# A change to a kernel

A Trainium2 kernel in Tile. Each change is traced through the code before it is run; then its result is given, and at the end why.

## The kernel

This version passes the check below.

~~~python
from contextlib import ExitStack
import concourse.bass as bass
import concourse.tile as tile
from concourse import mybir
from concourse.bass import ds, ts
from concourse.masks import make_identity
from concourse._compat import with_exitstack
F32 = mybir.dt.float32
FR = mybir.dt.float32r
BF = mybir.dt.bfloat16
I32 = mybir.dt.int32
U32 = mybir.dt.uint32
AF = mybir.ActivationFunctionType
ALU = mybir.AluOpType
AX = mybir.AxisListType
PSUM = bass.MemoryType.PSUM
DRAM = bass.MemoryType.DRAM
P = 128
NEG_INF = -1e9
LN_EPS = 1e-5
PRIOR_EPS = 1e-12
LORA_SCALING = 2.0
NV = 6
MV = (1 / 4, -1 / 6, -1 / 6, 1 / 24, 1 / 24, 1.0)
SLOT = {0: 0, 5: 1, 1: 2, 2: 3, 3: 4, 4: 5}
@with_exitstack
def preln_block_kernel(
    ctx: ExitStack,
    tc: tile.TileContext,
    x: bass.AP,
    conv_w: bass.AP,
    wq: bass.AP,
    wk: bass.AP,
    wv: bass.AP,
    wo: bass.AP,
    proj_w: bass.AP,
    proj_b: bass.AP,
    biases: bass.AP,
    w_base: bass.AP,
    b_base: bass.AP,
    lora_a: bass.AP,
    lora_b: bass.AP,
    active: bass.AP,
    causal: bass.AP,
    out: bass.AP,
):
    nc = tc.nc
    N, L, D = x.shape
    C = conv_w.shape[2]
    NDC = D // P
    NCC = C // P
    W, HD = wq.shape
    NWC = W // P
    NHP = HD // P
    DH = 64
    O = w_base.shape[1]
    EA = active.shape[1]
    R = 8
    E = lora_b.shape[0] // R
    RA = R + 1
    ZC = EA * RA
    J = L // 4
    JN = N * J
    TC = 512
    JC = TC // 4
    NB = TC // P
    NCHUNK = N * L // TC
    SCALE = 1.0 / 8.0
    xf = x.rearrange("n l d -> (n l) d")
    of = out.rearrange("n l d -> (n l) d")
    const = ctx.enter_context(tc.tile_pool(name="const", bufs=1))
    small = ctx.enter_context(tc.tile_pool(name="small", bufs=4))
    dram = ctx.enter_context(tc.tile_pool(name="dram", bufs=1, space=DRAM))
    identr = const.tile([P, P], FR, name="identr")
    ident = identr.bitcast(F32)
    mhalf = const.tile([P, 1], F32, name="mhalf")
    nc.gpsimd.memset(mhalf, -0.5)
    peps = const.tile([P, 1], F32, name="peps")
    nc.gpsimd.memset(peps, PRIOR_EPS)
    mask = const.tile([P, P], F32, name="mask")
    bia = const.tile([P, 32], F32, name="bia")
    bq8 = const.tile([P, NHP], F32, name="bq8")
    asel = const.tile([P, EA, NDC * RA + 2], F32, name="asel")
    lbias = const.tile([P, EA], F32, name="lbias")
    mdr = [dram.tile([NCHUNK, P, NV, JC], F32, name=f"mdr{c}") for c in range(NCC)]
    ohd = [dram.tile([NWC, P, 2, TC], F32, name=f"ohd{ch}") for ch in range(NCHUNK)]
    bg = ctx.enter_context(tc.tile_pool(name="bg", bufs=1))
    t2p = ctx.enter_context(tc.tile_pool(name="t2p", bufs=6))
    t4p = ctx.enter_context(tc.tile_pool(name="t4p", bufs=12))
    A4 = NHP + 3
    BIG = max(NDC * N * (2 * J + 1), 2 * NWC * 2 * HD, 4 * 2 * (ZC + O))
    def big(name, shape, dt):
        n = 1
        for k in shape:
            n *= k
        return bg.tile([P, BIG], dt, tag="big", name=name)[:, :n]
    def t2(name):
        return t2p.tile([P, TC], F32, tag="t2", name=name)
    eye = t2("eye")[:, :P]
    make_identity(nc, eye)
    nc.vector.tensor_copy(identr, eye)
    def t4(name, shape, dt=FR):
        return t4p.tile([P, *shape], dt, tag="t4", name=name)
    def split(hi, lo, src, on_pool=False):
        nc.scalar.copy(hi, src)
        eng = nc.gpsimd if on_pool else nc.vector
        return eng.tensor_tensor(lo, src, hi, ALU.subtract)
    def rstd_of(var, n):
        ve = small.tile([P, 1], F32, tag="lnve", name=f"lnve_{n}")
        nc.gpsimd.tensor_scalar(ve, var, LN_EPS, None, ALU.add)
        rs = small.tile([P, 1], F32, tag="lnrs", name=f"lnrs_{n}")
        nc.gpsimd.tensor_tensor(rs, ve, mhalf, ALU.pow)
        return rs
    def stats(src, n):
        st = small.tile([P, 2, 6], F32, tag="lnst", name=f"lnst_{n}")
        for h in range(2):
            nc.vector.bn_stats(st[:, h, :], src[:, ts(h, D // 2)])
        mv = small.tile([P, 2], F32, tag="lnmv", name=f"lnmv_{n}")
        nc.vector.bn_aggr(mv, st.rearrange("p a b -> p (a b)"))
        return mv
    def layernorm(dst, src, n):
        mv = stats(src, n)
        rs = rstd_of(mv[:, 1:2], n)
        nc.vector.tensor_scalar(dst, src, mv[:, 0:1], rs, ALU.subtract, ALU.mult)
    def three(ps, l, r, first, last):
        for i, (a, b) in enumerate(((0, 0), (0, 1), (1, 0))):
            nc.tensor.matmul(ps, l[a], r[b], start=first and i == 0, stop=last and i == 2)
    def wrap_index(dst, src, shape, tag):
        ng = small.tile(shape, I32, tag=tag, name=tag)
        nc.vector.tensor_scalar(ng, src, 0, E, ALU.is_lt, ALU.mult)
        nc.vector.tensor_tensor(dst, src, ng, ALU.add)
        nc.vector.tensor_scalar(dst, dst, 0, E - 1, ALU.max, ALU.min)
    ER = EA * R
    ZK = 3 * ER + 2
    bb = const.tile([P, O], FR, name="bb")
    idx_b = const.tile([3 * ER, 1], I32, name="idx_b")
    row = const.tile([P, 1], I32, name="row")
    row_r = const.tile([P, 1], I32, name="row_r")
    def gather_experts():
        act_a = const.tile([P, EA], I32, name="act_a")
        nc.sync.dma_start(act_a, active.to_broadcast([P, EA]))
        act_b = const.tile([3 * ER, 1], I32, name="act_b")
        for i in range(3):
            nc.sync.dma_start(
                act_b[ts(i, ER), :],
                active.rearrange("o e -> e o")[:, :, None].to_broadcast([EA, R, 1]),
            )
        nc.gpsimd.iota(row, pattern=[[0, 1]], base=0, channel_multiplier=1)
        nc.vector.tensor_scalar(row_r, row, R - 1, None, ALU.bitwise_and)
        idx_a = const.tile([P, EA], I32, name="idx_a")
        wrap_index(idx_a, act_a, [P, EA], "nga")
        nc.vector.tensor_scalar(idx_a, idx_a, P, None, ALU.mult)
        nc.vector.tensor_tensor(idx_a, idx_a, row.to_broadcast([P, EA]), ALU.add)
        wrap_index(idx_b, act_b, [3 * ER, 1], "ngb")
        nc.vector.tensor_scalar(idx_b, idx_b, R, None, ALU.mult)
        nc.vector.tensor_tensor(idx_b, idx_b, row_r[: 3 * ER, :], ALU.add)
        for e in range(EA):
            nc.gpsimd.indirect_dma_start(
                out=asel[:, e, :],
                out_offset=None,
                in_=lora_a,
                in_offset=bass.IndirectOffsetOnAxis(ap=idx_a[:, e : e + 1].bitcast(U32), axis=0),
            )
        nc.scalar.activation(lbias, asel[:, :, NDC * RA + 1], AF.Ln, bias=peps)
        nc.vector.tensor_tensor(lbias, lbias, asel[:, :, NDC * RA], ALU.add)
    def load_bb():
        is_lo = const.tile([ZK, 1], F32, name="is_lo")
        nc.vector.memset(is_lo[: 2 * ER], 0.0)
        nc.vector.memset(is_lo[ts(2, ER)], 1.0)
        nc.vector.tensor_scalar(row_r[ds(3 * ER, 2)], row[ds(3 * ER, 2)], 1, None, ALU.bitwise_and)
        nc.vector.tensor_copy(is_lo[ds(3 * ER, 2)], row_r[ds(3 * ER, 2)])
        sign = const.tile([ZK, 1], F32, name="sign")
        nc.vector.tensor_scalar(sign, is_lo, -2.0, 1.0, ALU.mult, ALU.add)
        raw = t4("braw", (O,), F32)[:ZK]
        nc.gpsimd.indirect_dma_start(
            out=raw[: 3 * ER],
            out_offset=None,
            in_=lora_b,
            in_offset=bass.IndirectOffsetOnAxis(ap=idx_b[:, :].bitcast(U32), axis=0),
        )
        nc.sync.dma_start(raw[3 * ER :], b_base.to_broadcast([2, O]))
        hi = t4("bhi", (O,))[:ZK]
        nc.scalar.copy(hi, raw)
        nc.scalar.mul(hi, hi, sign)
        nc.vector.scalar_tensor_tensor(bb[:ZK], raw, is_lo, hi, ALU.mult, ALU.add)
    right = ctx.enter_context(ExitStack())
    xep = right.enter_context(tc.tile_pool(name="xep", bufs=1, side="right"))
    xo = big("xo", (N, NDC, 2 * J + 1), F32).rearrange("p (n c j) -> p c n j", c=NDC, n=N)
    xe = xep.tile([P, N, NDC, 2 * J + 1], F32, name="xe").rearrange("p n c j -> p c n j")
    for n in range(N):
        nc.gpsimd.memset(xo[:, :, n, 0:1].rearrange("p c x -> p (c x)"), 0.0)
        nc.gpsimd.memset(xe[:, :, n, J : J + 1].rearrange("p c x -> p (c x)"), 0.0)
    home = {3: (xo, 1), 1: (xo, J + 1), 0: (xe, 0), 2: (xe, J + 1)}
    ph1 = ctx.enter_context(ExitStack())
    t3p = ph1.enter_context(tc.tile_pool(name="t3p", bufs=23))
    ps_m = ph1.enter_context(tc.tile_pool(name="ps_m", bufs=6, space=PSUM))
    ps_t = ph1.enter_context(tc.tile_pool(name="ps_t", bufs=2, space=PSUM))
    def t3(name, dt=F32):
        return t3p.tile([P, C], dt, tag="t3", name=name)
    xg = x.rearrange("n (b p r) d -> n b r p d", p=P, r=4)
    xts = {}
    def load_x(r, n, b):
        xt = t4(f"xt_{n}_{b}_{r}", (D,), F32)
        nc.sync.dma_start(xt, xg[n, b, r])
        xts[r, n, b] = xt
    tiles = [
        (r, n, b) for rs in ((3, 1), (0, 2)) for n in range(N) for b in range(L // TC) for r in rs
    ]
    moments = {}
    def ln_stats(i):
        k = "%d_%d_%d" % tiles[i]
        mv = stats(xts[tiles[i]], k)
        rs = rstd_of(mv[:, 1:2], k)
        moments[i] = mv, rs
    def ln_scale(i):
        k = "%d_%d_%d" % tiles[i]
        xt = xts[tiles[i]]
        mv, rs = moments.pop(i)
        if 4 <= i < 8 or (i >= 8 and i % 2 == 0):
            nb = small.tile([P, 1], F32, tag="lnnb", name=f"lnnb_{k}")
            nc.gpsimd.tensor_scalar(nb, mv[:, 0:1], rs, -1.0, ALU.mult, ALU.mult)
            nc.scalar.activation(xt, xt, AF.Identity, bias=nb, scale=rs)
        else:
            nc.vector.tensor_scalar(xt, xt, mv[:, 0:1], rs, ALU.subtract, ALU.mult)
    def ln_transpose(i):
        r, n, b = tiles[i]
        k = f"{n}_{b}_{r}"
        xt = xts.pop(tiles[i])
        dst, off = home[r]
        for h in range(2):
            pt = ps_t.tile([P, 4, P], F32, tag="tr", name=f"tr_{k}_{h}")
            for c in range(4):
                nc.tensor.transpose(pt[:, c, :], xt[:, ts(4 * h + c, P)], ident)
            nc.scalar.copy(dst[:, ts(h, 4), n, ds(off + b * P, P)], pt)
    raws, us, ukeep, vkeep = {}, {}, {}, {}
    def load_g(v, dc):
        raws[v, dc] = []
        for k in {0: (0,), 5: (2,)}.get(v, (0, 1, 2)):
            g = t3(f"g_{v}_{dc}_{k}")
            nc.sync.dma_start(g, conv_w[k, ts(dc, P), :])
            raws[v, dc].append(g)
    def weights(v, dc):
        if v in (0, 5):
            (u,) = raws.pop((v, dc))
        elif v in (1, 3):
            g0, g1, g2 = raws.pop((v, dc))
            if v == 1:
                nc.gpsimd.tensor_tensor(g0, g0, g2, ALU.add)
                nc.vector.tensor_tensor(g2, g0, g1, ALU.subtract)
                nc.vector.tensor_tensor(g0, g0, g1, ALU.add)
            else:
                nc.scalar.mul(g2, g2, 4.0)
                nc.gpsimd.tensor_tensor(g0, g0, g2, ALU.add)
                nc.vector.scalar_tensor_tensor(g2, g1, -2.0, g0, ALU.mult, ALU.add)
                nc.vector.scalar_tensor_tensor(g0, g1, 2.0, g0, ALU.mult, ALU.add)
            u, ukeep[v + 1, dc] = g0, g2
        else:
            u = ukeep.pop((v, dc))
        hl = [t3(f"u{i}_{v}_{dc}", FR) for i in range(2)]
        split(hl[0], hl[1], u, v in (0, 2, 4, 5) and dc % 2 == 1)
        us[v, dc] = hl
    def parts(dc, n):
        o, e = xo[:, dc, n, :], xe[:, dc, n, :]
        return (
            o[:, :, 0:J], e[:, :, 0:J], o[:, :, ds(J + 1, J)],
            e[:, :, ds(J + 1, J)], o[:, :, 1 : J + 1], e[:, :, 1 : J + 1],
        )
    pairs = [(v, n, dc) for v in (0, 5) for n in range(N) for dc in range(0, NDC, 2)]
    begun, vts = {}, {}
    def begin(q):
        v, n, dc = pairs[q]
        i = 0 if v == 0 else 1
        d = parts(ds(dc, 2), n)
        a = t2(f"va_{q}").rearrange("p (c j) -> p c j", c=2)
        nc.vector.scalar_tensor_tensor(a, d[i + 2], -5.0, d[i + 4], ALU.mult, ALU.add)
        nc.vector.scalar_tensor_tensor(a, d[i], 4.0, a, ALU.mult, ALU.add)
        begun[q] = a
    def finish(q):
        vt = t4(f"v_{q}", (2, 2, J))
        ins = split(vt[:, 0], vt[:, 1], begun.pop(q))
        vts[q] = [[vt[:, i, c, :] for i in range(2)] for c in range(2)]
        return ins
    def values_of(v, dc):
        k = f"{v}_{dc}"
        def tmp(name):
            return t2(f"{name}_{k}").rearrange("p (n j) -> p n j", n=N)
        d = parts(dc, slice(None))
        if v in (1, 3):
            if dc % 2 == 0:
                vkeep[v + 1, dc // 2] = t4(f"vkeep_{v}_{dc}", (2, N, J), F32)
            kp = vkeep[v + 1, dc // 2][:, dc % 2]
            a, b = tmp("va"), tmp("vb")
            if v == 1:
                nc.vector.scalar_tensor_tensor(a, d[2], -4.0, d[4], ALU.mult, ALU.add)
                nc.vector.scalar_tensor_tensor(b, d[1], -4.0, d[3], ALU.mult, ALU.add)
                nc.gpsimd.tensor_tensor(kp, a, b, ALU.subtract)
                nc.vector.tensor_tensor(a, a, b, ALU.add)
            else:
                nc.gpsimd.tensor_tensor(a, d[4], d[2], ALU.subtract)
                nc.vector.tensor_tensor(b, d[3], d[1], ALU.subtract)
                nc.vector.scalar_tensor_tensor(kp, b, -2.0, a, ALU.mult, ALU.add)
                nc.vector.scalar_tensor_tensor(a, b, 2.0, a, ALU.mult, ALU.add)
        else:
            a = vkeep[v, dc // 2][:, dc % 2]
        vt = t4(f"v_{k}", (2, N, J))
        split(vt[:, 0], vt[:, 1], a)
        return [vt[:, i].rearrange("p n j -> p (n j)") for i in range(2)]
    def evacuate(v, c, pm):
        st = t2(f"m_{v}_{c}")
        if v == 1:
            nc.scalar.activation(st, pm, AF.Identity, bias=bia[:, 24 + c : 25 + c], scale=MV[v])
        else:
            nc.scalar.activation(st, pm, AF.Copy, scale=MV[v])
        nc.scalar.dma_start(
            mdr[c][:, :, SLOT[v], :].rearrange("h p j -> p h j"),
            st.rearrange("p (h j) -> p h j", h=NCHUNK),
        )
        return st
    def mm(pm, v, dc, c, vt, first, last):
        three(pm, [u[:, ts(c, P)] for u in us[v, dc]], vt, first, last)
    AHEAD = 4
    order = [(v, dc) for v in (1, 2, 3, 4) for dc in range(NDC)]
    made = {}
    def make(i):
        if i < len(order):
            v, dc = order[i]
            weights(v, dc)
            made[v, dc] = values_of(v, dc)
    def load_ahead(i):
        if i < len(order) and order[i][0] in (1, 3):
            load_g(*order[i])
    for t in tiles[:4]:
        load_x(*t)
    nc.gpsimd.dma_start(bia, biases)
    nc.scalar.mul(bq8, bia[:, 0:NHP], SCALE)
    for dc in range(4):
        load_g(0, dc)
        if dc % 2:
            load_x(*tiles[4 + dc // 2])
    for t in tiles[6:8]:
        load_x(*t)
    for dc in range(4, NDC):
        load_g(0, dc)
    for t in tiles[8:12]:
        load_x(*t)
    with tc.manual_schedule(engines={mybir.EngineType.DVE}):
        ln_stats(0)
        for i in range(4):
            if i < 3:
                ln_stats(i + 1)
            else:
                weights(0, 0)
            ln_scale(i)
            ln_transpose(i)
        ln_stats(4)
        begin(0)
        begin(1)
        first = finish(0)
    with tc.issue_after(first.ins):
        for q in range(-2, len(pairs)):
            if q + 2 < len(pairs):
                v, n, dc = pairs[q + 2]
                if n == 0:
                    for d in (dc, dc + 1):
                        if (v, d) not in us:
                            weights(v, d)
                if q + 2 > 1:
                    begin(q + 2)
                if q + 2 > 0:
                    finish(q + 2)
            t = q + 6
            if t < len(tiles):
                if t > 4:
                    ln_stats(t)
                ln_scale(t)
                ln_transpose(t)
            if q < 0:
                continue
            v, n, dc = pairs[q]
            if (n, dc) == (0, 0):
                pms = [ps_m.tile([P, JN], F32, tag="m", name=f"pm_{v}_{c}") for c in range(NCC)]
            for i in range(2):
                for c in range(NCC):
                    mm(
                        pms[c][:, ts(n, J)], v, dc + i, c, vts[q][i],
                        dc + i == 0, dc + i == NDC - 1,
                    )
            if q < 4:
                load_g(5, dc)
                load_g(5, dc + 1)
            elif q < 8:
                load_x(*tiles[12 + dc // 2])
            elif q < 12:
                load_ahead(dc // 2)
            else:
                make(dc // 2)
            if (n, dc) == (1, NDC - 2):
                for c in range(NCC):
                    evacuate(v, c, pms[c])
    for i in range(AHEAD + 1):
        load_ahead(AHEAD + i)
    for i, (v, dc) in enumerate(order[: 3 * NDC]):
        make(i + AHEAD)
        load_ahead(i + 2 * AHEAD + 1)
        if dc == 0:
            pms = [ps_m.tile([P, JN], F32, tag="m", name=f"pm_{v}_{c}") for c in range(NCC)]
        vt = made.pop((v, dc))
        for c in range(NCC):
            mm(pms[c], v, dc, c, vt, dc == 0, dc == NDC - 1)
        if dc == NDC - 1:
            for c in range(NCC):
                evacuate(v, c, pms[c])
    right.close()
    wrp = right.enter_context(tc.tile_pool(name="wrp", bufs=1, side="right", reuse_waits="tile"))
    wqk = big("wqk", (2, 2, NWC, HD), FR).rearrange("p (q h c f) -> p q h c f", q=2, h=2, c=NWC)
    WR = max(2 * NWC * HD, 2 * 2 * (ZC + O))
    def wr(tag, name):
        return wrp.tile([P, WR], FR, tag=tag, name=name)
    wvt = wr("wr0", "wvt")[:, : 2 * NWC * HD].rearrange("p (h c f) -> p h c f", h=2, c=NWC)
    wot = wr("wr1", "wot")[:, : 2 * NHP * W].rearrange("p (h c f) -> p h c f", h=2, c=NHP)
    def load_split(dst, src, n):
        k, f = dst.shape[2:]
        per = max(1, 512 // f)
        for i in range(0, k, per):
            for a in range(0, f, 512):
                w = min(f, 512)
                raw = t3(f"raw_{n}_{i}_{a}")[:, : per * w].rearrange("p (c f) -> p c f", c=per)
                nc.sync.dma_start(
                    raw, src.rearrange("(c p) f -> p c f", p=P)[:, ds(i, per), ds(a, w)]
                )
                split(dst[:, 0, ds(i, per), ds(a, w)], dst[:, 1, ds(i, per), ds(a, w)], raw)
    load_split(wqk[:, 0], wq, "wq")
    load_split(wqk[:, 1], wk, "wk")
    nc.sync.dma_start(mask, causal)
    gather_experts()
    pms = [ps_m.tile([P, JN], F32, tag="m", name=f"pm_4_{c}") for c in range(NCC)]
    for dc in range(NDC // 2):
        make(3 * NDC + dc + AHEAD)
        for c in range(NCC):
            mm(pms[c], 4, dc, c, made[4, dc], dc == 0, False)
    ys, ms = {}, {}
    def tokens(ch, c, pool_tile, last=None):
        k = f"{ch}_{c}"
        if (ch, c) not in ms:
            m = pool_tile(f"ml_{k}").rearrange("p (v j) -> p v j", v=NV)
            nv = NV - 1 if ch == 0 else NV
            nc.sync.dma_start(m[:, :nv], mdr[c][ch, :, :nv])
            ms[ch, c] = m
            if ch == 0:
                return
        m = ms.pop((ch, c))
        pq = t2(f"pq_{k}").rearrange("p (a b j) -> p a b j", a=2, b=2)
        if last is None:
            m1, m2 = m[:, 2:6:2, :], m[:, 3:6:2, :]
            nc.vector.tensor_tensor(pq[:, 0], m1, m2, ALU.add)
            nc.vector.tensor_tensor(pq[:, 1], m1, m2, ALU.subtract)
        else:
            nc.vector.tensor_tensor(pq[:, 0, 0], m[:, 2], m[:, 3], ALU.add)
            nc.vector.tensor_tensor(pq[:, 1, 0], m[:, 2], m[:, 3], ALU.subtract)
            nc.vector.tensor_tensor(pq[:, 0, 1], m[:, 4], last, ALU.add)
            nc.vector.tensor_tensor(pq[:, 1, 1], m[:, 4], last, ALU.subtract)
        y = t2(f"y_{k}").rearrange("p (b r j) -> p b r j", b=NB, r=4)
        def blk(ap):
            return ap.rearrange("p (b j) -> p b j", b=NB)
        p1, p2, q1, q2 = (blk(pq[:, i, j]) for i in range(2) for j in range(2))
        nc.vector.tensor_tensor(y[:, :, 0, :], p1, p2, ALU.add)
        nc.vector.scalar_tensor_tensor(y[:, :, 1, :], q2, 2.0, q1, ALU.mult, ALU.add)
        nc.vector.scalar_tensor_tensor(y[:, :, 2, :], p2, 4.0, p1, ALU.mult, ALU.add)
        nc.vector.scalar_tensor_tensor(y[:, :, 3, :], q2, 8.0, q1, ALU.mult, ALU.add)
        y03 = y[:, :, 0:4:3, :].rearrange("p b r j -> p r b j")
        nc.vector.tensor_tensor(
            y03, y03, m[:, 0:2, :].rearrange("p r (b j) -> p r b j", b=NB), ALU.add
        )
        yt = t4(f"yt_{k}", (2, TC))
        yf = y.rearrange("p b r j -> p (b r j)")
        split(yt[:, 0], yt[:, 1], yf)
        ys[ch, c] = yt
    for c in range(NCC):
        tokens(0, c, t3)
    load_split(wvt, wv, "wv")
    load_split(wot, wo, "wo")
    load_bb()
    for c in range(NCC):
        for dc in range(NDC // 2, NDC):
            mm(pms[c], 4, dc, c, made[4, dc], False, dc == NDC - 1)
        st = evacuate(4, c, pms[c])
        tokens(0, c, t3, st[:, :JC])
    ph1.close()
    ap_ = ctx.enter_context(tc.tile_pool(name="att", bufs=2, reuse_waits="tile"))
    ps_b = ctx.enter_context(tc.tile_pool(name="ps_b", bufs=4, space=PSUM, reuse_waits="tile"))
    ps_s = ctx.enter_context(tc.tile_pool(name="ps_s", bufs=4, space=PSUM, reuse_waits="tile"))
    def ml(name):
        return ap_.tile([P, NV * JC], F32, tag="ml", name=name)
    def a4(name, shape, dt=F32):
        return ap_.tile([P, *shape], dt, tag="a4", name=name, bufs=A4)
    vhs, ps, oTs = {}, {}, {}
    def values(ch, g):
        vh = ap_.tile([P, NB, 512], F32, tag="vh", name=f"vh_{ch}_{g}")
        for b in range(NB):
            pv = ps_b.tile([P, 512], F32, tag="mm", name=f"pv_{ch}_{g}_{b}")
            for wc in range(NWC):
                yt = ys[ch, 2 * NWC + wc]
                three(
                    pv,
                    [yt[:, i, ts(b, P)] for i in range(2)],
                    [wvt[:, i, wc, ts(g, 512)] for i in range(2)],
                    wc == 0, wc == NWC - 1,
                )
            if b % 2 == 0:
                nc.vector.tensor_copy(vh[:, b, :], pv)
            else:
                nc.scalar.copy(vh[:, b, :], pv)
        vhs[g] = vh
    def queries_keys(ch, hp):
        res = []
        for q, (b_ap, sc) in enumerate(((bq8, SCALE), (bia[:, NHP : 2 * NHP], 1.0))):
            pq = ps_b.tile([P, TC], F32, tag="mm", name=f"pq_{ch}_{hp}_{q}")
            for wc in range(NWC):
                yt = ys[ch, q * NWC + wc]
                three(
                    pq,
                    [wqk[:, q, i, wc, ts(hp, P)] for i in range(2)],
                    [yt[:, i] for i in range(2)],
                    wc == 0, wc == NWC - 1,
                )
            qh = t2(f"qk_{ch}_{hp}_{q}")
            nc.scalar.activation(qh, pq, AF.Identity, bias=b_ap[:, hp : hp + 1], scale=sc)
            res.append(qh)
        return res
    def scores(ch, hp, qh, kh):
        s = [ps_s.tile([P, NB, P], F32, tag="tr", name=f"s_{ch}_{hp}_{j}") for j in range(2)]
        for j in range(2):
            for b in range(NB):
                nc.tensor.matmul(
                    s[j][:, b, :],
                    qh[ts(j, DH), ts(b, P)],
                    kh[ts(j, DH), ts(b, P)],
                    start=True,
                    stop=True,
                )
        p = a4(f"p_{ch}_{hp}", (2 * NB, P))
        for j in range(2):
            nc.vector.tensor_tensor(
                p[:, ts(j, NB), :], s[j], mask[:, None, :].to_broadcast([P, NB, P]), ALU.add
            )
        nmx = small.tile([P, 2 * NB], F32, tag="nmx", name=f"nmx_{ch}_{hp}")
        nc.vector.tensor_reduce(nmx, p, AX.X, ALU.max, negate=True)
        sm = small.tile([P, 2 * NB], F32, tag="sm", name=f"sm_{ch}_{hp}")
        for i in range(2 * NB):
            nc.scalar.activation(
                p[:, i, :],
                p[:, i, :],
                AF.Exp,
                bias=nmx[:, i : i + 1],
                accum_out=sm[:, i : i + 1],
            )
        rs = small.tile([P, 2 * NB], F32, tag="rs", name=f"rs_{ch}_{hp}")
        nc.vector.reciprocal(rs, sm)
        nc.gpsimd.tensor_tensor(
            p, p, rs[:, :, None].to_broadcast([P, 2 * NB, P]), ALU.mult
        )
        ps[ch, hp] = p
    def transpose_p(ch, hp):
        p = ps.pop((ch, hp))
        pT = a4(f"pT_{ch}_{hp}", (2, TC))
        for j in range(2):
            pt = ps_s.tile([P, TC], F32, tag="tr", name=f"pt_{ch}_{hp}_{j}")
            for b in range(NB):
                nc.tensor.transpose(pt[:, ts(b, P)], p[:, j * NB + b, :], ident)
            if j == 0:
                nc.vector.tensor_copy(pT[:, j, :], pt)
            else:
                nc.scalar.copy(pT[:, j, :], pt)
        return pT
    def attend(ch, hp, vh, pT):
        po = ps_b.tile([P, TC], F32, tag="mm", name=f"po_{ch}_{hp}")
        for b in range(NB):
            for j in range(2):
                nc.tensor.matmul(
                    po[ts(j, DH), ts(b, P)],
                    vh[:, b, ds((hp % 4) * P + j * DH, DH)],
                    pT[:, j, ts(b, P)],
                    start=True,
                    stop=True,
                )
        oT = a4(f"oT_{ch}_{hp}", (2, TC), FR)
        bv = bia[:, 2 * NHP + hp : 2 * NHP + hp + 1]
        nc.scalar.activation(oT[:, 0], po, AF.Identity, bias=bv)
        nc.vector.scalar_tensor_tensor(oT[:, 1], po, bv, oT[:, 0], ALU.add, ALU.subtract)
        oTs[hp] = oT
    pws, oht = {}, {}
    def out_proj(ch, h0, h1):
        for wc in range(NWC):
            if h0 == 0:
                pws[wc] = ps_b.tile([P, TC], F32, tag="mm", name=f"pw_{ch}_{wc}")
            for hp in range(h0, h1):
                three(
                    pws[wc],
                    [wot[:, i, hp, ts(wc, P)] for i in range(2)],
                    [oTs[hp][:, i] for i in range(2)],
                    hp == 0, hp == NHP - 1,
                )
            if h1 < NHP:
                continue
            pw = pws.pop(wc)
            oh = t4(f"oh_{ch}_{wc}", (2, TC))
            bo = bia[:, 30 + wc : 31 + wc]
            nc.scalar.activation(oh[:, 0], pw, AF.Identity, bias=bo)
            nc.vector.scalar_tensor_tensor(oh[:, 1], pw, bo, oh[:, 0], ALU.add, ALU.subtract)
            if ch < NCHUNK - 2:
                nc.sync.dma_start(ohd[ch][wc], oh.bitcast(F32))
            else:
                oht[ch, wc] = oh
    pwt = {}
    def load_pw():
        for wc in range(NWC):
            if wc == 1:
                pwt["b"] = t4("projb", (D,), F32)
                nc.sync.dma_start(pwt["b"], proj_b.to_broadcast([P, D]))
            pwt[wc] = [t4(f"pw{i}_{wc}", (D,)) for i in range(2)]
            for h in range(D // TC):
                raw = t2(f"raw_pw_{wc}_{h}")
                nc.sync.dma_start(raw, proj_w[ts(wc, P), ts(h, TC)])
                split(*(t[:, ts(h, TC)] for t in pwt[wc]), raw)
    wb = []
    def split_wb(t, k):
        t = t.rearrange("p (h c f) -> p h c f", h=2, c=k)
        for c in range(k):
            dc = len(wb)
            for h in range(O // TC):
                raw = t2(f"raw_wb_{dc}_{h}")
                nc.sync.dma_start(raw, w_base[ts(dc, P), ts(h, TC)])
                w = ds(ZC + h * TC, TC)
                split(t[:, 0, c, w], t[:, 1, c, w], raw, dc % 2 == 1)
            za = asel[:, :, ds(dc * RA, RA)]
            split(
                t[:, 0, c, :ZC].rearrange("p (e r) -> p e r", e=EA),
                t[:, 1, c, :ZC].rearrange("p (e r) -> p e r", e=EA),
                za,
            )
            wb.append([t[:, h, c, :] for h in range(2)])
    xr_of = xf.rearrange("(g j r) d -> g r j d", j=32, r=4)
    or_of = of.rearrange("(g j r) d -> g r j d", j=32, r=4)
    res, xTs = {}, {}
    def load_oh(ch):
        for wc in range(NWC):
            oht[ch, wc] = t4(f"oht_{ch}_{wc}", (2, TC))
            nc.sync.dma_start(oht[ch, wc].bitcast(F32), ohd[ch][wc])
    def load_xr(g):
        res[g] = a4(f"xr_{g}", (D,))
        nc.sync.dma_start(res[g], xr_of[g])
    def residual(g):
        ch, b = g // NB, g % NB
        xr = res[g]
        nc.gpsimd.tensor_tensor(xr, xr, pwt["b"], ALU.add)
        for h in range(D // 512):
            pp = ps_s.tile([P, 512], F32, tag="tr", name=f"pp_{g}_{h}")
            for wc in range(NWC):
                three(
                    pp,
                    [oht[ch, wc][:, i, ts(b, P)] for i in range(2)],
                    [pwt[wc][i][:, ts(h, 512)] for i in range(2)],
                    wc == 0, wc == NWC - 1,
                )
            nc.vector.tensor_tensor(xr[:, ts(h, 512)], pp, xr[:, ts(h, 512)], ALU.add)
        xn = a4(f"xn_{g}", (D,))
        layernorm(xn, xr, f"b{g}")
        res[g] = (xr, xn)
    def transpose_x(g):
        xn = res[g][1]
        xT = [a4(f"xT{i}_{g}", (NDC, P), FR) for i in range(2)]
        for h in range(2):
            pt = ps_s.tile([P, 4, P], F32, tag="tr", name=f"trx_{g}_{h}")
            for c in range(4):
                nc.tensor.transpose(pt[:, c, :], xn[:, ts(4 * h + c, P)], ident)
            split(xT[0][:, ts(h, 4), :], xT[1][:, ts(h, 4), :], pt)
        xTs[g] = xT
    cuts = [(0, 354), (354, 708), (708, ZC + O)]
    last_cuts = [(0, 402), (402, 804), (804, ZC + O)]
    def gate(g, pz):
        lg = small.tile([P, EA], F32, tag="lg", name=f"lg_{g}")
        nc.vector.tensor_tensor(lg, pz[:, :, R], lbias, ALU.add)
        nm = small.tile([P, 1], F32, tag="nm", name=f"nm_{g}")
        nc.vector.tensor_reduce(nm, lg, AX.X, ALU.max, negate=True)
        al = small.tile([P, EA], F32, tag="al", name=f"al_{g}")
        asum = small.tile([P, 1], F32, tag="asum", name=f"asum_{g}")
        nc.scalar.activation(al, lg, AF.Exp, bias=nm, accum_out=asum)
        ar = small.tile([P, 1], F32, tag="ar", name=f"ar_{g}")
        nc.vector.reciprocal(ar, asum)
        a2 = small.tile([P, EA], F32, tag="a2", name=f"a2_{g}")
        nc.vector.tensor_scalar(a2, al, ar, LORA_SCALING, ALU.mult, ALU.mult)
        zs = small.tile([P, ER], F32, tag="zs", name=f"zs_{g}")
        nc.vector.tensor_tensor(
            zs.rearrange("p (e r) -> p e r", r=R),
            pz[:, :, 0:R],
            a2[:, :, None].to_broadcast([P, EA, R]),
            ALU.mult,
        )
        zr = small.tile([P, ZK], FR, tag="zr", name=f"zr_{g}")
        nc.vector.memset(zr[:, 3 * ER :].bitcast(F32), 1.0)
        nc.vector.tensor_copy(zr[:, ts(0, ER)], zs)
        nc.vector.tensor_tensor(zr[:, ts(1, ER)], zs, zr[:, ts(0, ER)], ALU.subtract)
        nc.vector.tensor_copy(zr[:, ts(2, ER)], zs)
        return zr
    def ffn(g, last):
        x2 = res.pop(g)[0]
        xT = xTs.pop(g)
        def add_lora(zT, py, a, b):
            nc.tensor.matmul(
                py, zT, bb[:ZK, a:b], start=False, stop=True, skip_group_check=a == 0
            )
            nc.vector.tensor_tensor(x2[:, a:b], py, x2[:, a:b], ALU.add)
            if last:
                nc.sync.dma_start(or_of[g][:, :, a:b], x2[:, a:b])
        def lora():
            pzt = ps_s.tile([ZK, P], FR, tag="tr", name=f"pzt_{g}")
            nc.tensor.transpose(pzt, zr, identr)
            zT = small.tile([ZK, P], FR, tag="zT", name=f"zT_{g}", bufs=2)
            nc.scalar.copy(zT, pzt)
            return zT
        pys = []
        for k, (a, b) in enumerate(last_cuts if last else cuts):
            py = ps_b.tile([P, b - a], F32, tag="mm", name=f"py_{g}_{k}")
            for dc in range(NDC):
                if last and k == 2 and dc == 0:
                    zT = lora()
                if last and k == 2 and dc == 3:
                    while pys:
                        add_lora(zT, *pys.pop(0))
                three(
                    py,
                    [xT[i][:, dc, :] for i in range(2)],
                    [wb[dc][i][:, a:b] for i in range(2)],
                    dc == 0, k == 0 and dc == NDC - 1,
                )
            if k == 0:
                zr = gate(g, py[:, :ZC].rearrange("p (e r) -> p e r", e=EA))
                py, a = py[:, ZC:], ZC
            pys.append((py, a - ZC, b - ZC))
        if not last:
            zT = lora()
        while pys:
            add_lora(zT, *pys.pop(0))
        if not last:
            nc.sync.dma_start(or_of[g], x2)
    gs = [ch * NB + b for ch in (2, 3, 0, 1) for b in range(NB)]
    SKEW = 2
    steps = [(ch, hp) for ch in range(NCHUNK) for hp in range(NHP)]
    last = len(steps)
    qks = {0: queries_keys(*steps[0])}
    for i in range(last + SKEW):
        if i + 1 < last:
            qks[i + 1] = queries_keys(*steps[i + 1])
        pT = None
        if i >= SKEW:
            pT = transpose_p(*steps[i - SKEW])
        if i < last:
            ch, hp = steps[i]
            scores(ch, hp, *qks.pop(i))
            if ch + 1 < NCHUNK and 1 <= hp <= NCC:
                tokens(ch + 1, hp - 1, ml)
        if i >= SKEW:
            pch, php = steps[i - SKEW]
            if php % 4 == 0:
                values(pch, php // 4)
            attend(pch, php, vhs[php // 4], pT)
            if pch < NCHUNK - 1:
                if php == NHP - 1:
                    out_proj(pch, 0, NHP)
            elif php >= 3:
                out_proj(pch, 0 if php == 3 else php, php + 1)
        if i == last - 6:
            load_pw()
        if i == last - 4:
            for g in gs[:3]:
                load_xr(g)
        if i == last:
            residual(gs[0])
        if i == last + 1:
            transpose_x(gs[0])
            residual(gs[1])
        if i == last - 2:
            split_wb(big("wb0", (2, 4, ZC + O), FR), 4)
        if i == last - 1:
            split_wb(wr("wr0", "wb1")[:, : 4 * (ZC + O)], 2)
    split_wb(wr("wr1", "wb2")[:, : 4 * (ZC + O)], 2)
    for i, g in enumerate(gs):
        if i % NB == 0 and i // NB < 2:
            load_oh(i // NB)
        if i + 1 < len(gs):
            transpose_x(gs[i + 1])
        if i + 2 < len(gs):
            if i + 3 < len(gs):
                load_xr(gs[i + 3])
            residual(gs[i + 2])
        if i + 1 < len(gs):
            ffn(g, False)
    with tc.manual_schedule(engines={mybir.EngineType.PE}):
        ffn(gs[-1], True)
def kernel(**inputs):
    import numpy as np
    import concourse.bacc as bacc
    from concourse.bass_utils import run_bass_kernel_spmd
    a = {k: np.asarray(v) for k, v in inputs.items()}
    at = {k[len("L0_attn_"):]: v for k, v in a.items() if k.startswith("L0_attn_")}
    ff = {k[len("L0_ffn_"):]: v for k, v in a.items() if k.startswith("L0_ffn_")}
    dm = at["conv_w"].shape[1]
    ndc = dm // P
    w, h, dh = at["wq"].shape
    e, r, _ = ff["lora_A"].shape
    o = ff["W_base"].shape[0]
    def column(v):
        return v.reshape(-1, P).T
    la = np.concatenate(
        [
            ff["lora_A"].reshape(e, r, ndc, P).transpose(0, 3, 2, 1),
            ff["router_W"].reshape(e, ndc, P).transpose(0, 2, 1)[..., None],
        ],
        axis=-1,
    ).reshape(e, P, ndc * (r + 1))
    per_expert = np.stack([ff["router_b"], ff["domain_prior"]], axis=-1)
    la = np.concatenate([la, np.broadcast_to(per_expert[:, None, :], (e, P, 2))], axis=-1)
    at_row = 4 * (np.arange(P) % 32) + np.arange(P) // 32
    causal = np.where(at_row[:, None] >= at_row[None, :], 0.0, NEG_INF).astype(np.float32)
    arrays = {
        "x": at["inputs"],
        "conv_w": at["conv_w"],
        "wq": at["wq"].reshape(w, h * dh),
        "wk": at["wk"].reshape(w, h * dh),
        "wv": at["wv"].reshape(w, h * dh),
        "wo": at["wo"].reshape(h * dh, w),
        "proj_w": at["proj_w"],
        "proj_b": at["proj_b"].reshape(1, -1),
        "biases": np.concatenate(
            [column(at[k]) for k in ("bq", "bk", "bv", "conv_b", "bo")], axis=1
        ),
        "w_base": ff["W_base"].T,
        "b_base": ff["b_base"].reshape(1, -1),
        "lora_a": la.reshape(e * P, -1),
        "lora_b": ff["lora_B"].transpose(0, 2, 1).reshape(e * r, o),
        "active": ff["active"].reshape(1, -1),
        "causal": causal,
    }
    arrays = {f"in_{k}": np.ascontiguousarray(v) for k, v in arrays.items()}
    nc = bacc.Bacc("TRN2", target_bir_lowering=False, num_devices=1)
    args = [
        nc.dram_tensor(k, v.shape, mybir.dt.from_np(v.dtype), kind="ExternalInput").ap()
        for k, v in arrays.items()
    ]
    shape = at["inputs"].shape[:2] + (o,)
    args.append(nc.dram_tensor("out_0", shape, F32, kind="ExternalOutput").ap())
    with tile.TileContext(nc, schedule_with_timeline_sim=True) as tc:
        preln_block_kernel(tc, *args)
    r = run_bass_kernel_spmd(nc, [arrays], core_ids=[0])
    return r.results[0]["out_0"]
~~~

## The check

Each version is built for the chip and then run in the instruction-level simulator with its race detector on. The run must end, and the outputs must be finite and agree with the reference within bounds. A version can fail by a data race, a semaphore race, a deadlock, NaN or inf, wrong values, a read of memory that it has not written, or a refusal by the build. The simulator fills memory that was never written with NaN and refuses most reads of bytes that still belong to an earlier tile. Tile gives a tile its slot at its first write; tiles of one tag take their slots in the order in which the code first writes them, while other ready work may be reordered; a deadlock over slots is found when the kernel is built. The race detector takes semaphore waits and drains, with what follows from them, as order. Queue order serves between TensorE's matmuls and transposes, except in the row-tile case below; on another engine it does not order a compute instruction's write after an earlier compute instruction's read, whatever the distance. It also counts as data races, when nothing orders them, two engines on one PSUM bank and 32-partition quadrant, reads included; two matmuls from different row tiles of one tiling mode into one bank and quadrant; and two Pool instructions in which different Q7 cores both read or both write the same 16 partitions, the cores being counted from each operand's start partition. A wait on an engine's compute instruction covers its earlier compute instructions. Most reads of SBUF or PSUM bytes last written under another tensor's name are refused, padding included.

## Change 1, to the kernel above

~~~diff
--- before.py
+++ after.py
@@ -105,6 +105,9 @@
         nc.scalar.copy(hi, src)
         eng = nc.gpsimd if on_pool else nc.vector
         return eng.tensor_tensor(lo, src, hi, ALU.subtract)
+    def split_dve(hi, lo, src):
+        nc.scalar.copy(hi, src)
+        return nc.vector.tensor_tensor(lo, src, hi, ALU.subtract)
     def rstd_of(var, n):
         ve = small.tile([P, 1], F32, tag="lnve", name=f"lnve_{n}")
         nc.gpsimd.tensor_scalar(ve, var, LN_EPS, None, ALU.add)
@@ -185,18 +188,19 @@
         nc.vector.scalar_tensor_tensor(bb[:ZK], raw, is_lo, hi, ALU.mult, ALU.add)
     right = ctx.enter_context(ExitStack())
     xep = right.enter_context(tc.tile_pool(name="xep", bufs=1, side="right"))
-    xo = big("xo", (N, NDC, 2 * J + 1), F32).rearrange("p (n c j) -> p c n j", c=NDC, n=N)
-    xe = xep.tile([P, N, NDC, 2 * J + 1], F32, name="xe").rearrange("p n c j -> p c n j")
+    xo = big("xo", (NDC, N, 2 * J + 1), F32).rearrange("p (c n j) -> p c n j", c=NDC, n=N)
+    xe = xep.tile([P, NDC, N, 2 * J + 1], F32, name="xe")
     for n in range(N):
         nc.gpsimd.memset(xo[:, :, n, 0:1].rearrange("p c x -> p (c x)"), 0.0)
         nc.gpsimd.memset(xe[:, :, n, J : J + 1].rearrange("p c x -> p (c x)"), 0.0)
     home = {3: (xo, 1), 1: (xo, J + 1), 0: (xe, 0), 2: (xe, J + 1)}
     ph1 = ctx.enter_context(ExitStack())
     t3p = ph1.enter_context(tc.tile_pool(name="t3p", bufs=23))
-    ps_m = ph1.enter_context(tc.tile_pool(name="ps_m", bufs=6, space=PSUM))
-    ps_t = ph1.enter_context(tc.tile_pool(name="ps_t", bufs=2, space=PSUM))
+    ps_m = ph1.enter_context(tc.tile_pool(name="ps_m", bufs=8, space=PSUM))
     def t3(name, dt=F32):
         return t3p.tile([P, C], dt, tag="t3", name=name)
+    def bank(name):
+        return ps_m.tile([P, JN], F32, tag="m", name=name)
     xg = x.rearrange("n (b p r) d -> n b r p d", p=P, r=4)
     xts = {}
     def load_x(r, n, b):
@@ -209,26 +213,42 @@
     moments = {}
     def ln_stats(i):
         k = "%d_%d_%d" % tiles[i]
-        mv = stats(xts[tiles[i]], k)
-        rs = rstd_of(mv[:, 1:2], k)
-        moments[i] = mv, rs
+        xt = xts[tiles[i]]
+        if i % 2 == 0:
+            mv = stats(xt, k)
+            rs = rstd_of(mv[:, 1:2], k)
+            mean = mv[:, 0:1]
+        else:
+            junk = t4(f"junk_{k}", (D,), F32)
+            sx = small.tile([P, 1], F32, tag="lnsx", name=f"lnsx_{k}")
+            nc.scalar.activation(junk, xt, AF.Copy, accum_out=sx)
+            nm = small.tile([P, 1], F32, tag="lnnm", name=f"lnnm_{k}")
+            nc.gpsimd.tensor_scalar(nm, sx, -1.0 / D, None, ALU.mult)
+            sq = small.tile([P, 1], F32, tag="lnsq", name=f"lnsq_{k}")
+            nc.scalar.activation(junk, xt, AF.Square, bias=nm, accum_out=sq)
+            va = small.tile([P, 1], F32, tag="lnva", name=f"lnva_{k}")
+            nc.gpsimd.tensor_scalar(va, sq, 1.0 / D, None, ALU.mult)
+            rs = rstd_of(va, k)
+            mean = small.tile([P, 1], F32, tag="lnme", name=f"lnme_{k}")
+            nc.gpsimd.tensor_scalar(mean, nm, -1.0, None, ALU.mult)
+        moments[i] = mean, rs
     def ln_scale(i):
         k = "%d_%d_%d" % tiles[i]
         xt = xts[tiles[i]]
-        mv, rs = moments.pop(i)
-        if 4 <= i < 8 or (i >= 8 and i % 2 == 0):
+        mean, rs = moments.pop(i)
+        if i < 4 and i % 2 == 0:
+            nc.vector.tensor_scalar(xt, xt, mean, rs, ALU.subtract, ALU.mult)
+        else:
             nb = small.tile([P, 1], F32, tag="lnnb", name=f"lnnb_{k}")
-            nc.gpsimd.tensor_scalar(nb, mv[:, 0:1], rs, -1.0, ALU.mult, ALU.mult)
+            nc.gpsimd.tensor_scalar(nb, mean, rs, -1.0, ALU.mult, ALU.mult)
             nc.scalar.activation(xt, xt, AF.Identity, bias=nb, scale=rs)
-        else:
-            nc.vector.tensor_scalar(xt, xt, mv[:, 0:1], rs, ALU.subtract, ALU.mult)
     def ln_transpose(i):
         r, n, b = tiles[i]
         k = f"{n}_{b}_{r}"
         xt = xts.pop(tiles[i])
         dst, off = home[r]
         for h in range(2):
-            pt = ps_t.tile([P, 4, P], F32, tag="tr", name=f"tr_{k}_{h}")
+            pt = bank(f"tr_{k}_{h}").rearrange("p (c j) -> p c j", c=4)
             for c in range(4):
                 nc.tensor.transpose(pt[:, c, :], xt[:, ts(4 * h + c, P)], ident)
             nc.scalar.copy(dst[:, ts(h, 4), n, ds(off + b * P, P)], pt)
@@ -245,66 +265,71 @@
         elif v in (1, 3):
             g0, g1, g2 = raws.pop((v, dc))
             if v == 1:
-                nc.gpsimd.tensor_tensor(g0, g0, g2, ALU.add)
+                nc.vector.tensor_tensor(g0, g0, g2, ALU.add)
                 nc.vector.tensor_tensor(g2, g0, g1, ALU.subtract)
                 nc.vector.tensor_tensor(g0, g0, g1, ALU.add)
             else:
-                nc.scalar.mul(g2, g2, 4.0)
-                nc.gpsimd.tensor_tensor(g0, g0, g2, ALU.add)
+                nc.vector.scalar_tensor_tensor(g0, g2, 4.0, g0, ALU.mult, ALU.add)
                 nc.vector.scalar_tensor_tensor(g2, g1, -2.0, g0, ALU.mult, ALU.add)
                 nc.vector.scalar_tensor_tensor(g0, g1, 2.0, g0, ALU.mult, ALU.add)
             u, ukeep[v + 1, dc] = g0, g2
         else:
             u = ukeep.pop((v, dc))
         hl = [t3(f"u{i}_{v}_{dc}", FR) for i in range(2)]
-        split(hl[0], hl[1], u, v in (0, 2, 4, 5) and dc % 2 == 1)
+        split_dve(hl[0], hl[1], u)
         us[v, dc] = hl
     def parts(dc, n):
-        o, e = xo[:, dc, n, :], xe[:, dc, n, :]
+        o, e = (
+            t[:, dc, n, :] if isinstance(n, int) else t[:, dc].rearrange("p c n j -> p (c n) j")
+            for t in (xo, xe)
+        )
         return (
             o[:, :, 0:J], e[:, :, 0:J], o[:, :, ds(J + 1, J)],
             e[:, :, ds(J + 1, J)], o[:, :, 1 : J + 1], e[:, :, 1 : J + 1],
         )
-    pairs = [(v, n, dc) for v in (0, 5) for n in range(N) for dc in range(0, NDC, 2)]
+    def ends(d, i, a):
+        nc.vector.scalar_tensor_tensor(a, d[i + 2], -5.0, d[i + 4], ALU.mult, ALU.add)
+        nc.vector.scalar_tensor_tensor(a, d[i], 4.0, a, ALU.mult, ALU.add)
+    first_units = [(0, 0, 2), (0, 2, 2), (0, 4, 4), (1, 0, 4), (1, 4, 4)]
     begun, vts = {}, {}
     def begin(q):
-        v, n, dc = pairs[q]
-        i = 0 if v == 0 else 1
-        d = parts(ds(dc, 2), n)
-        a = t2(f"va_{q}").rearrange("p (c j) -> p c j", c=2)
-        nc.vector.scalar_tensor_tensor(a, d[i + 2], -5.0, d[i + 4], ALU.mult, ALU.add)
-        nc.vector.scalar_tensor_tensor(a, d[i], 4.0, a, ALU.mult, ALU.add)
+        n, dc, k = first_units[q]
+        a = t4(f"va_0_{q}", (4, J), F32)[:, :k]
+        ends(parts(ds(dc, k), n), 0, a)
         begun[q] = a
     def finish(q):
-        vt = t4(f"v_{q}", (2, 2, J))
-        ins = split(vt[:, 0], vt[:, 1], begun.pop(q))
-        vts[q] = [[vt[:, i, c, :] for i in range(2)] for c in range(2)]
+        n, dc, k = first_units[q]
+        hl = [t4(f"v{i}_0_{q}", (4, J))[:, :k] for i in range(2)]
+        ins = split_dve(hl[0], hl[1], begun.pop(q))
+        for c in range(k):
+            vts[n, dc + c] = [h[:, c] for h in hl]
         return ins
     def values_of(v, dc):
         k = f"{v}_{dc}"
         def tmp(name):
-            return t2(f"{name}_{k}").rearrange("p (n j) -> p n j", n=N)
-        d = parts(dc, slice(None))
-        if v in (1, 3):
-            if dc % 2 == 0:
-                vkeep[v + 1, dc // 2] = t4(f"vkeep_{v}_{dc}", (2, N, J), F32)
-            kp = vkeep[v + 1, dc // 2][:, dc % 2]
+            return t4(f"{name}_{k}", (2 * N, J), F32)
+        d = parts(ds(dc, 2), None)
+        if v == 5:
+            a = tmp("va")
+            ends(d, 1, a)
+        elif v in (1, 3):
+            kp = vkeep[v + 1, dc] = tmp("vkeep")
             a, b = tmp("va"), tmp("vb")
             if v == 1:
                 nc.vector.scalar_tensor_tensor(a, d[2], -4.0, d[4], ALU.mult, ALU.add)
                 nc.vector.scalar_tensor_tensor(b, d[1], -4.0, d[3], ALU.mult, ALU.add)
-                nc.gpsimd.tensor_tensor(kp, a, b, ALU.subtract)
+                nc.vector.tensor_tensor(kp, a, b, ALU.subtract)
                 nc.vector.tensor_tensor(a, a, b, ALU.add)
             else:
-                nc.gpsimd.tensor_tensor(a, d[4], d[2], ALU.subtract)
+                nc.vector.tensor_tensor(a, d[4], d[2], ALU.subtract)
                 nc.vector.tensor_tensor(b, d[3], d[1], ALU.subtract)
                 nc.vector.scalar_tensor_tensor(kp, b, -2.0, a, ALU.mult, ALU.add)
                 nc.vector.scalar_tensor_tensor(a, b, 2.0, a, ALU.mult, ALU.add)
         else:
-            a = vkeep[v, dc // 2][:, dc % 2]
-        vt = t4(f"v_{k}", (2, N, J))
-        split(vt[:, 0], vt[:, 1], a)
-        return [vt[:, i].rearrange("p n j -> p (n j)") for i in range(2)]
+            a = vkeep.pop((v, dc))
+        hl = [t4(f"v{i}_{k}", (2 * N, J)) for i in range(2)]
+        split_dve(hl[0], hl[1], a)
+        return [[h[:, ts(c, N)].rearrange("p n j -> p (n j)") for h in hl] for c in range(2)]
     def evacuate(v, c, pm):
         st = t2(f"m_{v}_{c}")
         if v == 1:
@@ -318,17 +343,19 @@
         return st
     def mm(pm, v, dc, c, vt, first, last):
         three(pm, [u[:, ts(c, P)] for u in us[v, dc]], vt, first, last)
-    AHEAD = 4
-    order = [(v, dc) for v in (1, 2, 3, 4) for dc in range(NDC)]
+    order = [(v, dc) for v in (5, 1, 2, 3, 4) for dc in range(0, NDC, 2)]
     made = {}
     def make(i):
         if i < len(order):
             v, dc = order[i]
             weights(v, dc)
-            made[v, dc] = values_of(v, dc)
+            weights(v, dc + 1)
+            made[v, dc], made[v, dc + 1] = values_of(v, dc)
     def load_ahead(i):
-        if i < len(order) and order[i][0] in (1, 3):
-            load_g(*order[i])
+        if i < len(order) and order[i][0] in (5, 1, 3):
+            v, dc = order[i]
+            load_g(v, dc)
+            load_g(v, dc + 1)
     for t in tiles[:4]:
         load_x(*t)
     nc.gpsimd.dma_start(bia, biases)
@@ -341,7 +368,7 @@
         load_x(*t)
     for dc in range(4, NDC):
         load_g(0, dc)
-    for t in tiles[8:12]:
+    for t in tiles[8:10]:
         load_x(*t)
     with tc.manual_schedule(engines={mybir.EngineType.DVE}):
         ln_stats(0)
@@ -352,62 +379,64 @@
                 weights(0, 0)
             ln_scale(i)
             ln_transpose(i)
-        ln_stats(4)
         begin(0)
         begin(1)
         first = finish(0)
+    AHEAD = 2
     with tc.issue_after(first.ins):
-        for q in range(-2, len(pairs)):
-            if q + 2 < len(pairs):
-                v, n, dc = pairs[q + 2]
-                if n == 0:
-                    for d in (dc, dc + 1):
-                        if (v, d) not in us:
-                            weights(v, d)
-                if q + 2 > 1:
-                    begin(q + 2)
-                if q + 2 > 0:
-                    finish(q + 2)
-            t = q + 6
-            if t < len(tiles):
-                if t > 4:
-                    ln_stats(t)
-                ln_scale(t)
-                ln_transpose(t)
-            if q < 0:
-                continue
-            v, n, dc = pairs[q]
-            if (n, dc) == (0, 0):
-                pms = [ps_m.tile([P, JN], F32, tag="m", name=f"pm_{v}_{c}") for c in range(NCC)]
-            for i in range(2):
+        weights(0, 1)
+        finish(1)
+        for dc in (2, 3):
+            weights(0, dc)
+        begin(2)
+        finish(2)
+        todo = list(range(4, len(tiles)))
+        def normalize(k):
+            for i in todo[:k]:
+                ln_stats(i)
+                ln_scale(i)
+                ln_transpose(i)
+            del todo[:k]
+        pms = [bank(f"pm_0_{c}") for c in range(NCC)]
+        for q, (n, dc, k) in enumerate(first_units):
+            if q < 2:
+                normalize(2)
+                for d in (4 + 2 * q, 5 + 2 * q):
+                    weights(0, d)
+                if q == 1:
+                    begin(3)
+                    finish(3)
+            elif q == 2:
+                begin(4)
+                finish(4)
+            if q >= 1:
+                normalize(2)
+            for i in range(dc, dc + k):
                 for c in range(NCC):
-                    mm(
-                        pms[c][:, ts(n, J)], v, dc + i, c, vts[q][i],
-                        dc + i == 0, dc + i == NDC - 1,
-                    )
-            if q < 4:
-                load_g(5, dc)
-                load_g(5, dc + 1)
-            elif q < 8:
-                load_x(*tiles[12 + dc // 2])
-            elif q < 12:
-                load_ahead(dc // 2)
+                    mm(pms[c][:, ts(n, J)], 0, i, c, vts[n, i], i == 0, i == NDC - 1)
+            if q == 0:
+                load_ahead(0)
+                for t in tiles[10:12]:
+                    load_x(*t)
+            elif q == 1:
+                for t in tiles[12:16]:
+                    load_x(*t)
             else:
-                make(dc // 2)
-            if (n, dc) == (1, NDC - 2):
-                for c in range(NCC):
-                    evacuate(v, c, pms[c])
-    for i in range(AHEAD + 1):
-        load_ahead(AHEAD + i)
-    for i, (v, dc) in enumerate(order[: 3 * NDC]):
+                load_ahead(q - 1)
+            if q >= 3:
+                make(q - 3)
+        for c in range(NCC):
+            evacuate(0, c, pms[c])
+    for i, (v, dc) in enumerate(order[: 4 * NDC // 2]):
+        load_ahead(i + AHEAD + 2)
         make(i + AHEAD)
-        load_ahead(i + 2 * AHEAD + 1)
         if dc == 0:
-            pms = [ps_m.tile([P, JN], F32, tag="m", name=f"pm_{v}_{c}") for c in range(NCC)]
-        vt = made.pop((v, dc))
-        for c in range(NCC):
-            mm(pms[c], v, dc, c, vt, dc == 0, dc == NDC - 1)
-        if dc == NDC - 1:
+            pms = [bank(f"pm_{v}_{c}") for c in range(NCC)]
+        for d in (dc, dc + 1):
+            vt = made.pop((v, d))
+            for c in range(NCC):
+                mm(pms[c], v, d, c, vt, d == 0, d == NDC - 1)
+        if dc == NDC - 2:
             for c in range(NCC):
                 evacuate(v, c, pms[c])
     right.close()
@@ -433,9 +462,10 @@
     load_split(wqk[:, 1], wk, "wk")
     nc.sync.dma_start(mask, causal)
     gather_experts()
-    pms = [ps_m.tile([P, JN], F32, tag="m", name=f"pm_4_{c}") for c in range(NCC)]
+    pms = [bank(f"pm_4_{c}") for c in range(NCC)]
     for dc in range(NDC // 2):
-        make(3 * NDC + dc + AHEAD)
+        if dc % 2 == 0:
+            make(len(order) - NDC // 2 + dc // 2 + AHEAD)
         for c in range(NCC):
             mm(pms[c], 4, dc, c, made[4, dc], dc == 0, False)
     ys, ms = {}, {}
~~~

### Trace

1. Diff in order.
- `split_dve`: ACT copy for the high part, DVE subtract for the low part.
- `xo`, `xe`: order becomes (c, n, j); byte count unchanged.
- `ps_m` grows from 6 to 8 banks and `ps_t` goes; transposes and accumulators share tag "m".
- `ln_stats`: odd tiles use ACT sums, a `junk` tile in tag "t4" and five new `small` tags.
- `ln_scale`: only tiles 0 and 2 on DVE, the rest on ACT.
- `weights`: additions move from Pool to DVE.
- `parts`, `ends`, `first_units`, `begin`, `finish`, `values_of`: v=0 goes by units; v=5 goes through `values_of`, for both n and two dc at once; temporaries move from "t2" to "t4".
- `order` gains v=5 and steps by two dc; `make` and `load_ahead` follow.
- Loads: `tiles[8:10]` first, 10 to 15 inside the loop.
- First loop rewritten with `normalize`, then the main loop and the v=4 half loop.

2. Shapes. The bias columns (24 for conv_b, 30 for bo) give NHP=8, NCC=6, NWC=2. `gs` over chunks 0 to 3 gives NCHUNK=4, and the old evacuation at `(1, NDC - 2)` gives N=2. So L=1024, J=256, JN=512, D=1024, NDC=8, C=768. ER=32 from the partition starts 64 and 96, so EA=4 and ZC=36.

3. Space: do five new small tags fit? t3 is 23*3072=70656, t4 12*4096=49152, t2 6*2048=12288, big 8480*4=33920, const about 6816, small before about 5376. The larger right side is wrp, 2*4240*4=33920. The sum is 212128. Five tags of four 32-byte slots add 640, making 212768. The Trainium skill's SBUF page leaves about 208 KiB, 212992 bytes. It fits, with little to spare, under that padding.

4. The layout change: is merging c and n in `parts` legal? In (c, n, j) order, c steps 1026 and n steps 513, so `"p c n j -> p (c n) j"` merges into one step of 513. For an integer n, `t[:, dc, n, :]` gives [P, k, 513]. Both match the `[P, k, J]` and `[P, 4, J]` destinations. The memsets still cover column 0 of `xo` and column J of `xe` for each c and n.

5. New statistics. Is the odd path right? `sx` is the row sum, `nm = -sx/D`, `Square` with bias `nm` sums squared deviations, `va = sq/D`, and `mean = -nm`. The accumulator outputs are F32 [P,1] in SBUF. Pool reads only SBUF. `ln_scale` then uses bias -mean*rs. The values agree with bn_aggr.

6. Tag "m" slots. Tiles 0 to 3 write eight transpose banks, each freed after its ACT copy. Tiles 4 and 5 come before the first `mm` of q=0, which first writes the six `pm_0` banks. Two banks then remain for transposes of tiles 6 to 15, two per tile. For v=5, at least four of the six new banks wait for `evacuate(0, c, ...)`, which precedes them. No cycle. One bank holds 512 F32, and `pm` has its n=0 and n=1 halves in separate columns; does the start of n=1 disturb n=0? The n=0 group (units 0 to 2) is finished before unit 3 starts, and per the skill's PSUM page `first_mm` clears bits and not data. The sums stand.

7. Tag "t4" slots. First writes run: xt 0 to 9 (10), junk 1, junk 3 (12), va_0_0, va_0_1, v0 and v1 of unit 0. Tiles 0 to 3 and both junks are free by then. After `finish(1)` the live ones are xt 4 to 9 and four value tiles, 10. `begin(2)` makes 11, v0 of unit 2 makes 12, and v1 of unit 2 needs a thirteenth. Does that lock? Tile 4 is even, so `ln_stats(4)`, its ACT scale and its transposes need no t4 slot; that ready work may go first and frees xt 4. Then va_0_2 frees a slot for junk 5. No cycle follows.

8. Tag "t3" at the first `make`. Sixteen u tiles of v=0 plus g5 pairs from `load_ahead(0)`, `load_ahead(1)`, `load_ahead(2)` make 22 of 23. `weights(5, 0)` wants two more. Unit 3's matmuls stand before it in code and are the last readers of u_0 for dc 0 to 3, so slots come free.

9. Order of tiles against readers, v=0. `tiles` is `(3,1)` for n=0 (0 to 3), n=1 (4 to 7), then `(0,2)` for n=0 (8 to 11), n=1 (12 to 15). Unit 0 reads `xo` for n=0: tiles 0 to 3, written. `begin(3)` reads `xo` for n=1: q=0 normalizes 4 and 5, q=1 first normalizes 6 and 7, then `begin(3)`. Written. `begin(4)` at q=2 likewise.

10. Order of tiles against readers, v=5. The loop by hand: q=0 runs `normalize(2)` once, tiles 4, 5. q=1 runs it twice, tiles 6, 7, then 8, 9 through `if q >= 1`. q=2: 10, 11. q=3: 12, 13. q=4: 14, 15. Now `if q >= 3: make(q - 3)`: at q=3 `make(0)` runs with `order[0] = (5, 0)`. It calls `values_of(5, 0)`, with `d = parts(ds(dc, 2), None)`, both n. `ends(d, 1, a)` reads d[3], d[5] and d[1]: `e[:, :, ds(J + 1, J)]`, `e[:, :, 1 : J + 1]`, `e[:, :, 0:J]`.

11. Who wrote those bytes by then? For n=1, columns 0 to 127 come from tile 12 (r=0, b=0) and 257 to 384 from tile 13 (r=2, b=0). Columns 128 to 255 come from tile 14 (r=0, b=1) and 385 to 512 from tile 15 (r=2, b=1), by `nc.scalar.copy(dst[:, ts(h, 4), n, ds(off + b * P, P)], pt)`. Tiles 14 and 15 are normalized only at q=4, after `make(0)` in the code. The memset covers column 256 alone.

12. Can reordering save it? Dependencies come from the traced accesses. `make(0)` reads `xe` before the later copies write it, so the copies of 14 and 15 that write dc 0 and 1 gain a write-after-read edge on it and must come later on every schedule. `xe` is the first tile of its right-hand pool, so those bytes hold the simulator's NaN fill. `make(1)` at q=4 follows tiles 14 and 15 and is sound; only dc 0 and 1 of v=5 are hit.

13. Remaining places. The main loop runs i=0 to 15 and makes items 2 to 17; the half loop makes 18 and 19, ending at 20 items, `(4, 6)`. `load_ahead(i + 4)` follows `load_ahead(0)` to `load_ahead(3)`, so each pair loads once. `vkeep` is popped by v=2 and v=4. Nothing further fails here.

14. Weighing. The one certain fault is the read at q=3 of `xe` for n=1, b=1, before any instruction writes it. It should be met as a read of memory never written; a report as NaN on the way is the near alternative, since the same bytes carry the fill into v=5's products.

Verdict before the run: it reads memory that it has not written, or goes out of bounds (chance of passing: 4 in 100).

### Result

The version read memory that it had not written, or went out of bounds.

~~~text
RuntimeError: Attempt to read data for sbuf tensor xe_106 (id: 20) accessed memory that's partially uninitialized
~~~

## Why change 1 failed

Another version passed the same check. Against the failing version:

~~~diff
--- before.py
+++ after.py
@@ -399,18 +399,22 @@
             del todo[:k]
         pms = [bank(f"pm_0_{c}") for c in range(NCC)]
         for q, (n, dc, k) in enumerate(first_units):
-            if q < 2:
+            if q == 0:
                 normalize(2)
-                for d in (4 + 2 * q, 5 + 2 * q):
+                for d in (4, 5):
                     weights(0, d)
-                if q == 1:
-                    begin(3)
-                    finish(3)
+            elif q == 1:
+                normalize(2)
+                for d in (6, 7):
+                    weights(0, d)
+                begin(3)
+                finish(3)
             elif q == 2:
                 begin(4)
                 finish(4)
-            if q >= 1:
-                normalize(2)
+                normalize(4)
+            elif q == 3:
+                normalize(4)
             for i in range(dc, dc + k):
                 for c in range(NCC):
                     mm(pms[c][:, ts(n, J)], 0, i, c, vts[n, i], i == 0, i == NDC - 1)
~~~

The rule is in the message: a read of `xe` reached bytes never written. The code orders it so.

Tiles 4 and 5 are normalized at q=0 and 6 to 9 at q=1, where both `if q < 2:` and `if q >= 1:` fire. Tiles 10, 11 follow at q=2 and 12, 13 at q=3, before `make(q - 3)` runs `make(0)` for `order[0]`, (5, 0).

`values_of(5, 0)` takes `parts(ds(dc, 2), None)`, both sequences. The first instruction of `ends(d, 1, a)` reads d[3] and d[5]: `e[:, :, ds(J + 1, J)]` and `e[:, :, 1 : J + 1]`. For n=1, columns 385 to 512 come from tile 15 and 128 to 255 from tile 14, normalized only at q=4. Traced first, the read waits for no copy of tiles 14 and 15; those copies must wait for it. The message names `xe` but no instruction; v=0 reads only `xo`, and `make(0)` holds the only reads of `xe` that the code places before tiles 14 and 15, so the read is this one in `ends`.

The repair's `normalize(4)` at q=2 and q=3 puts tiles 12 to 15 before `make(0)`, a cure. The starting kernel had v=5 taken one n at a time, n=1 only after tile 15.

A chip would be harmed (not run): by the code's order, stale SBUF bytes would enter v=5 for dc 0 and 1.

The trace in hindsight. Steps 10 to 12 decided it: counting `normalize` per q, placing `make(0)` at q=3, and mapping tiles 14 and 15 to the missing columns of `xe`. The recount gives the same tiles and columns. 

Step 2 inferred EA=4, N and L from partition starts and conditions, since input shapes are not printed. Step 3 took about 6816 and 5376 bytes unitemised, so its margin rested on an estimate; the failure arose on a read, so the build had found space and no slot deadlock. The expectation in step 12 that the bytes are never-written fill is confirmed. Step 14 left NaN as the near alternative; the message settles it as an uninitialized read. No second fault was named.

To carry over. When a pass is widened from one sequence to both at once, or producers are rescheduled through overlapping `if` conditions, list per trip which tiles have been written before the first widened read in code order.
